# Cross-attention, linear self-attention and routed experts in a perceiver block

A Trainium2 kernel in raw Bass, and a series of changes to it. Each change is traced through the code, then its result is given.

The kernel runs one perceiver block in raw engine programs: layer norm and cross-attention over 8192 keys, then a linear self-attention with RMS-normalised keys and queries, then a router with experts. Most weights and activations are split into a high and a low float32r part, and PE sums three products for each pair. The main loop walks 64 key tiles: PE writes scores into banks 4 and 5, ScalarE keeps them in a ring of 22 slots, and VectorE tracks maxima and subtracts a shift renewed every 16 tiles, while exponents trail 19 steps and value products up to 22 steps behind the scores. SP loads key pairs into two-slot buffers, and Pool makes low parts and the terms of the value-bias row. Every order between engines comes from counting semaphores, because many buffers and all eight PSUM banks serve several phases.

## The inputs

The reference program's inputs, by name, type and shape:

~~~text
x: float32 [1, 512, 512]
ctx_1024: float32 [1, 8192, 512]
L0_xattn_Wq: float32 [512, 512]
L0_xattn_bq: float32 [512]
L0_xattn_Wk: float32 [512, 512]
L0_xattn_bk: float32 [512]
L0_xattn_Wv: float32 [512, 512]
L0_xattn_bv: float32 [512]
L0_xattn_Wo: float32 [512, 512]
L0_xattn_bo: float32 [512]
L0_attn_W_qkv: float32 [512, 1536]
L0_attn_qn_w: float32 [512]
L0_attn_kn_w: float32 [512]
L0_attn_W_out: float32 [512, 512]
L0_attn_b_out: float32 [512]
L0_ffn_Wr: float32 [512, 8]
L0_ffn_router_bias: float32 [8]
L0_ffn_Wg: float32 [4, 512, 256]
L0_ffn_Wu: float32 [4, 512, 256]
L0_ffn_Wd: float32 [4, 256, 512]
L0_ffn_conv_w: float32 [4, 1, 512]
L0_ffn_conv_b: float32 [512]
~~~

## The kernel

This version passes the check below. Parts that the changes do not touch are left out, as marked.

~~~python
from contextlib import ExitStack
import concourse.bass as bass
from concourse import mybir
ALU = mybir.AluOpType
ACT = mybir.ActivationFunctionType
AX = mybir.AxisListType
F32 = mybir.dt.float32
F32R = mybir.dt.float32r
P = 128
D = 512
C = D // P
T = 512
TT = T // P
KEYS = 8192
PK = 2 * P
NP = KEYS // PK
TILES = KEYS // P
SB = 16
NSB = TILES // SB
AHEAD = SB + 6
RING = 22
PB = 4
CNB = 3
HALF = T // 2
SCALE = float(D // 16) ** -0.5
LN_EPS = 1e-5
RMS_EPS = 1e-6
DEN_EPS = 1e-6
TOP_EPS = 1e-9
DH = 32
HG = P // DH
VW = P + HG
# ... lines 33 to 35 left out
LEAD = 3
SUB_LEAD = 8
PAIRED = ((NSB - 1) * SB - 2, NSB * SB - 2)
E = 8
EM = 4
HID = 256
IC = HID // P
M = EM * IC
TAPS = 4
WARM = 10
PAD = TAPS - 1
LOWEST = -3.0e38
ARENA = 184
PIECE = C * HID
PIECES = [("g", 0), ("u", 0), ("g", 1), ("u", 1), ("d", 0), ("g", 2), ("u", 2), ("d", 1), ("g", 3), ("u", 3),
          ("d", 2), ("d", 3)]
COLS = {}
NCOLS = 0
# ... lines 54 to 56 left out
ROWS = {"bo": (0, D), "kn": (D, 2 * D), "b_out": (2 * D, 3 * D), "rb": (3 * D, 3 * D + E)}
NROWS = 3 * D + E
def perceiver_block(nc, x, ctx_t, ctx_n, wq_t, wk_in, wv_in, wo_t, wqkv_in, wout_in, pieces, cols_in, rows_in, out):
    with ExitStack() as stack:
        def sb(name, shape, dt=F32, on=stack):
            return on.enter_context(nc.sbuf_tensor(name, shape, dt))
        def sem(name):
            return stack.enter_context(nc.semaphore(name))
        bank = stack.enter_context(nc.psum_tensor("bank", [P, 8, 512], F32))
# ... lines 66 to 79 left out
        def col(name, i):
            a = COLS[name] + i
            return cols[:, a:a + 1]
        def row(name):
            a, b = ROWS[name]
            return rows[:, a:b]
        def at(kib, name, shape, dt=F32):
            size = 4
            for n in shape[1:]:
                size *= n
            assert kib * 1024 + size <= ARENA * 1024
            return nc.alloc_sbuf_tensor_at(name, shape, dt, offset=base + int(kib * 1024))
        def parts(kib, name, shape):
            size = 4
            for n in shape[1:]:
                size *= n
            return at(kib, name + "_h", shape, F32R), at(kib + size / 1024, name + "_l", shape, F32R)
# ... lines 97 to 105 left out
        qT = parts(112, "qT", [P, C, T])
        qb = at(164, "qb", [P, C, T])
        bv_wo = at(24, "bv_wo", [P, D])
        bv_term = at(26, "bv_term", [P, D])
        y_bias = at(28, "y_bias", [P, D])
        wvo = parts(32, "wvo", [P, C, D])
        qk = parts(144, "qk", [P, C, T])
# ... lines 113 to 125 left out
        def stat(n, width=1):
            return small[:, n * TT:(n + width) * TT]
        block_max, run_max, shift_q, key_bias, biased_max, inv_den = (stat(n) for n in range(6))
        kvmask = at(172.5, "kvmask", [P, VW])
        lower = at(173.25, "lower", [P, E, E])
# ... lines 131 to 179 left out
        cols_loaded = sem("cols_loaded")
        rows_loaded = sem("rows_loaded")
        wq_loaded = [sem(f"wq_loaded{e}") for e in range(C)]
        wk_loaded = sem("wk_loaded")
# ... lines 184 to 187 left out
        piece_ready = sem("piece_ready")
        wq_high = sem("wq_high")
        wq_ready = sem("wq_ready")
        wk_high = sem("wk_high")
        wk_ready = sem("wk_ready")
        wv_high = sem("wv_high")
        wv_ready = sem("wv_ready")
        wo0_high = sem("wo0_high")
        wo0_ready = sem("wo0_ready")
        wo_high = sem("wo_high")
        wo_ready = sem("wo_ready")
        wvo_psum = sem("wvo_psum")
        wvoh_ready = sem("wvoh_ready")
        wvol_ready = sem("wvol_ready")
        bv_step = sem("bv_step")
        bv_term_ready = sem("bv_term_ready")
        bv_psum = sem("bv_psum")
        y_bias_ready = sem("y_bias_ready")
        rawt_loaded = [sem(f"rawt_loaded{b}") for b in range(2)]
        rawn_loaded = [sem(f"rawn_loaded{b}") for b in range(2)]
        w2_loaded = {name: sem(f"w2_{name}_loaded") for name in W2_ORDER}
        w2_high = sem("w2_high")
        w2_ready = sem("w2_ready")
        out_stored = sem("out_stored")
        ident_ready = sem("ident_ready")
        ones_ready = sem("ones_ready")
        pads_ready = sem("pads_ready")
        masks_ready = sem("masks_ready")
        bo_added = sem("bo_added")
        ln_step = sem("ln_step")
        var_ready = sem("var_ready")
# ... lines 219 to 227 left out
        qTl_ready = sem("qTl_ready")
        qb_step = sem("qb_step")
        wr_high = sem("wr_high")
        wr_ready = sem("wr_ready")
        qk_psum = sem("qk_psum")
        qkh_ready = sem("qkh_ready")
        qkl_ready = sem("qkl_ready")
        keyb_psum = sem("keyb_psum")
        init_done = sem("init_done")
        cth_ready = sem("cth_ready")
        ctl_ready = sem("ctl_ready")
        cnh_ready = sem("cnh_ready")
        cnl_ready = sem("cnl_ready")
# ... lines 241 to 302 left out
        def wait(eng, s, n):
            if isinstance(n, int) and n <= 0:
                return
            eng.wait_ge(s, n)
        def products_of(q):
            return (q + 1 + (q in PAIRED)) * C
        block = stack.enter_context(nc.Block())
        @block.sync
        def _(sp):
# ... lines 312 to 319 left out
            for b in range(2):
                sp.dma_start(raw_t[b][:], ctx_t[b]).then_inc(rawt_loaded[b], 16)
            sp.dma_start(rows[:], rows_in.partition_broadcast(P)).then_inc(rows_loaded, 16)
            for b in range(2):
                sp.dma_start(raw_n[b][:], ctx_n[b]).then_inc(rawn_loaded[b], 16)
            for p in range(2, NP + AHEAD // 2):
                if p < NP:
                    sp.wait_ge(ctl_ready, p - 1)
                    sp.dma_start(raw_t[p % 2][:], ctx_t[p]).then_inc(rawt_loaded[p % 2], 16)
                if p == NP + 3:
                    sp.wait_ge(ctl_ready, NP)
                    sp.dma_start(w2_raw["k"][:], wqkv_in[1]).then_inc(w2_loaded["k"], 16)
                if p == NP + 5:
# ... lines 333 to 353 left out
        def _(pool):
# ... lines 355 to 358 left out
            def split_wo(e):
                pool.wait_ge(wo_loaded[e], 16)
                pool.tensor_copy(wo[0][:, e, :], wo_raw[:, e, :]).then_inc(wo_high, 1)
                pool.wait_ge(wo_high, e)
                pool.tensor_tensor(wo[1][:, e, :], wo_raw[:, e, :], wo[0][:, e, :].bitcast(F32), ALU.subtract).then_inc(wo_ready, 1)
            pool.memset(ones[:], 1.0).then_inc(ones_ready, 1)
            for e in range(1, C):
                split_wo(e)
            for e in range(C):
                pool.wait_ge(wq_high, e + 1)
                pool.tensor_tensor(wq[1][:, e, :], wq_raw[:, e, :], wq[0][:, e, :].bitcast(F32), ALU.subtract).then_inc(wq_ready, 1)
            pool.wait_ge(wk_high, 1)
            pool.tensor_tensor(wk[1][:], wk_raw[:], wk[0][:].bitcast(F32), ALU.subtract).then_inc(wk_ready, 1)
            pool.wait_ge(cols_loaded, 16)
            a = COLS["wr"]
            pool.tensor_copy(wr[0][:].rearrange("p c e -> p (c e)"), cols[:, a:a + C * E]).then_inc(wr_high, 1)
            pool.wait_ge(wr_high, 1)
            pool.tensor_tensor(wr[1][:].rearrange("p c e -> p (c e)"), cols[:, a:a + C * E],
                               wr[0][:].rearrange("p c e -> p (c e)").bitcast(F32), ALU.subtract).then_inc(wr_ready, 1)
            pool.wait_ge(wv_ready, C)
            for e in range(C):
                dst = bv_term if e else bv_wo
                if e == 0:
                    pool.wait_ge(wo_loaded[0], 16)
                else:
                    pool.wait_ge(bv_step, 2 * e - 1)
                pool.tensor_scalar(dst[:], wo_raw[:, e, :], col("bv", e), None, ALU.mult).then_inc(bv_step, 1)
                if e:
                    pool.wait_ge(bv_step, 2 * e)
                    pool.tensor_tensor(bv_wo[:], bv_wo[:], bv_term[:], ALU.add).then_inc(bv_step, 1)
            pool.wait_ge(xn_ready, TT)
            pool.wait_ge(y_bias_ready, 1)
            for t in range(TT):
                pool.tensor_tensor(xs[:, t, :], xs[:, t, :], y_bias[:], ALU.add).then_inc(bo_added, 1)
            pool.memset(kvmask[:], 0.0).then_inc(masks_ready, 1)
            pool.memset(lower[:], 0.0).then_inc(masks_ready, 1)
# ... lines 395 to 407 left out
            def low_w2(name, h):
                part = slice(2 * h, 2 * h + 2)
                pool.wait_ge(w2_high, 2 * W2_ORDER.index(name) + h + 1)
                pool.tensor_tensor(w2[name][1][:, part, :], w2_raw[name][:, part, :], w2[name][0][:, part, :].bitcast(F32),
                                   ALU.subtract).then_inc(w2_ready, 1)
            for p in range(NP):
                pool.wait_ge(cnh_ready, p + 1)
                pool.tensor_tensor(cn[p % CNB][1][:], raw_n[p % 2][:], cn[p % CNB][0][:].bitcast(F32),
                                   ALU.subtract).then_inc(cnl_ready, 1)
                if 3 <= p % (SB // 2) < 3 + C and p > SB // 2:
                    n, c = p // (SB // 2), p % (SB // 2) - 3
                    pool.wait_ge(alpha_ready, n)
# ... lines 420 to 427 left out
            def split_piece(n):
                pool.wait_ge(piece_loaded[n % 2], 16 * (n // 2 + 1))
                pool.tensor_copy(piece[n][0][:], piece_raw[n % 2][:]).then_inc(piece_high, 1)
                pool.wait_ge(piece_high, n + 1)
                pool.tensor_tensor(piece[n][1][:], piece_raw[n % 2][:], piece[n][0][:].bitcast(F32),
                                   ALU.subtract).then_inc(piece_ready, 1)
# ... lines 434 to 437 left out
            for t in range(TT):
                pool.tensor_tensor(xs[:, t, :], xs[:, t, :], row("b_out"), ALU.add).then_inc(bout_added, 1)
            pool.wait_ge(v2_psum, TT)
            for n in range(4, 8):
# ... lines 442 to 444 left out
            for n in range(8, 10):
                split_piece(n)
            pool.wait_ge(z_psum, TT)
            for n in range(10, 12):
                split_piece(n)
        def terms_with(e, t):
            return e * TT + t + 1 + 2 * min(TT, IC * (e + 1))
        XT_BANKS = (0, 1, 2, 3)
        Q_BANKS = (0, 1, 2, 3)
        S_BANKS = (4, 5)
        MISC = 7
        WVO_BANKS = (4, 5, 6, 7)
        BV_BANK = 6
        Y_BANKS = (4, 5, 2, 3)
        X1_BANKS = (6, 7, 0, 1)
        KQV_BANKS = (4, 5, 2, 3, 6, 7)
        QT_BANKS = (0, 1)
        KV_BANKS = (2, 3, 4, 5)
        LA_BANKS = (6, 0, 2, 4)
        HEAD_BANKS = (6, 7, 0, 1)
        X2_BANKS = (4, 5, 6, 7)
        MASKS = 2 + 2 * HG + E - 1
        def p_bank(q):
            return (6, 5)[q % 2] if q >= TILES - AHEAD + 4 else 6
        @block.scalar
        def _(act):
            def std_of(n):
                t = n % TT
                act.wait_ge(var_ready, n + 1)
                act.activation(std[:, t:t + 1], var[:, t:t + 1], ACT.Sqrt).then_inc(std_ready, 1)
            def high_xT(n, banks):
                t = n % TT
                act.wait_ge(xnT_psum, n + 1 if n < TT else n + 1 - TT)
                act.copy(xT[0][:, :, t * P:(t + 1) * P],
                         bank[:, banks[t], :].rearrange("p (c t) -> p c t", c=C)).then_inc(xh_ready, 1)
            def apply_of(n):
                t = n % TT
                act.wait_ge(shift_ready, n + 1)
                act.activation(xn[:, t, :], xs[:, t, :], ACT.Identity, bias=shift[:, t:t + 1],
                               scale=rstd[:, t:t + 1]).then_inc(xn_ready, 1)
            def high_wq(e):
                act.wait_ge(wq_loaded[e], 16)
                act.copy(wq[0][:, e, :], wq_raw[:, e, :]).then_inc(wq_high, 1)
            def high_wv(e):
                act.wait_ge(wv_loaded[e], 16)
                act.copy(wv[0][:, e, :], wv_raw[:, e, :]).then_inc(wv_high, 1)
# ... lines 491 to 513 left out
            act.copy(wk[0][:], wk_raw[:]).then_inc(wk_high, 1)
            def high_ct(p):
                act.wait_ge(rawt_loaded[p % 2], 16 * (p // 2 + 1))
                wait(act, s_done, 2 * p - 2)
                act.copy(ct[p % 2][0][:], raw_t[p % 2][:]).then_inc(cth_ready, 1)
            def high_cn(p):
                act.wait_ge(rawn_loaded[p % 2], 16 * (p // 2 + 1))
                if p >= CNB:
                    act.wait_ge(pv_done, products_of(2 * (p - CNB) + 1))
                if p == 0:
                    act.wait_ge(init_done, 1)
                act.copy(cn[p % CNB][0][:], raw_n[p % 2][:]).then_inc(cnh_ready, 1)
            act.wait_ge(cols_loaded, 16)
            for c in range(C):
                act.wait_ge(q_psum, c + 1)
                act.activation(qT[0][:, c, :], bank[:, Q_BANKS[c], :], ACT.Identity, bias=col("bq", c)).then_inc(qTh_ready, 1)
                if c < 2:
                    high_ct(c)
            act.wait_ge(wvo_psum, C)
            for c in range(C):
                act.copy(wvo[0][:, c, :], bank[:, WVO_BANKS[c], :]).then_inc(wvoh_ready, 1)
            for c in range(C):
                act.wait_ge(qk_psum, c + 1)
                act.copy(qk[0][:, c, :], bank[:, Q_BANKS[c], :]).then_inc(qkh_ready, 1)
            def keep(i):
                act.wait_ge(s_done, i + 1)
                act.copy(ring[:, i % RING, :], bank[:, S_BANKS[i % 2], :]).then_inc(kept, 1)
            def exponents(q):
                act.wait_ge(sub_done, q + 1)
                if q >= PB:
                    act.wait_ge(pv_done, products_of(q - PB))
                act.activation(ph[q % PB][:], ring[:, q % RING, :], ACT.Exp, scale=SCALE).then_inc(ph_ready, 1)
                wait(act, den_done, q if p_bank(q) == p_bank(q - 1) else q - 1)
                if p_bank(q) == S_BANKS[1]:
                    act.wait_ge(max_done, TILES)
                act.activation(bank[:, p_bank(q), :], ring[:, q % RING, :], ACT.Exp, scale=SCALE).then_inc(exp_done, 1)
            def spread_shift(n):
                act.wait_ge(shift_psum, n + 1)
                wait(act, sub_done, (n - 1) * SB)
                act.copy(shift_b[n % 2][:], bank[:, MISC, :]).then_inc(shiftb_ready, 1)
            def rescale(n):
                act.wait_ge(alpha_diff, n)
                act.activation(alpha_b[:], alpha_b[:], ACT.Exp, scale=SCALE).then_inc(alpha_ready, 1)
            def high_w2(name, h):
                part = slice(2 * h, 2 * h + 2)
                act.wait_ge(w2_loaded[name], 16)
                if name == "k":
                    act.wait_ge(s_done, TILES)
                act.copy(w2[name][0][:, part, :], w2_raw[name][:, part, :]).then_inc(w2_high, 1)
            for s in range(TILES + AHEAD):
                k = s - AHEAD
                if s % 2 == 0 and 2 <= s // 2 + 1 < NP:
                    high_ct(s // 2 + 1)
                if s % SB == 4 and s > 2 * SB and s // SB <= NSB:
                    rescale(s // SB - 1)
                if 0 <= k + LEAD < TILES:
                    exponents(k + LEAD)
                if s < TILES:
                    keep(s)
                if k % 2 == 0 and 0 <= k // 2 + 2 < NP:
                    high_cn(k // 2 + 2)
                if s % SB == 2 and s > SB and s // SB <= NSB:
                    spread_shift(s // SB - 1)
                if k in W2_HIGH:
                    high_w2(*W2_HIGH[k])
            for c in range(C):
                act.wait_ge(acc_added, (NSB - 1) * C + c + 1)
                act.copy(onT[0][:, c, :], acc[:, c, :]).then_inc(xh_ready, 1)
            for h in range(2):
                high_w2("q", h)
            for h in range(2):
                high_w2("v", h)
            for t in range(TT):
                if t >= 2:
                    high_xT(2 * TT + t - 2, X1_BANKS)
                std_of(TT + t)
                apply_of(TT + t)
            act.wait_ge(w2_ready, 2 * 3)
            def root(t, s):
                act.wait_ge(ms_ready, 2 * t + s + 1)
                act.activation(rms[:, t, s:s + 1], rms[:, t, s:s + 1], ACT.Sqrt).then_inc(rms_ready, 1)
            def square_of(t, s, done):
                act.wait_ge(done, t + 1)
                wait(act, q_ssq, 2 * t + s)
                act.activation(square[:], bank[:, KQV_BANKS[(3 * t + s) % 6], :], ACT.Square,
                               accum_out=ssq[:, t, s:s + 1]).then_inc(q_ssq, 1)
                root(t, s)
            def queries(t):
                act.wait_ge(qsT_psum, t + 1)
                for c in range(C):
                    ins = act.activation(qrT[:, c, t * P:(t + 1) * P], bank[:, QT_BANKS[t % 2], c * P:(c + 1) * P],
                                         ACT.Relu, scale=col("qn", c))
                ins.then_inc(qrT_ready, 1)
            for t in range(TT):
                square_of(t, 0, k2_psum)
                square_of(t, 1, q2_psum)
                act.wait_ge(rrms_ready, 2 * t + 2)
                act.activation(qs[:, t, :], bank[:, KQV_BANKS[(3 * t + 1) % 6], :], ACT.Copy,
                               scale=rrms[:, t, 1:2]).then_inc(qs_ready, 1)
                act.wait_ge(v2_psum, t + 1)
                act.copy(vs[:, t, :, 0:P],
                         bank[:, KQV_BANKS[(3 * t + 2) % 6], :].rearrange("p (c k) -> p c k", c=C)).then_inc(v_ready, 1)
                if t < 2:
                    high_xT(2 * TT + t + 2, X1_BANKS)
# ... lines 618 to 622 left out
            def whole_xT(t):
                act.wait_ge(xl_ready, 4 * TT + t + 1)
                act.copy(xf[:, :, PAD + t * P:PAD + (t + 1) * P],
                         bank[:, X2_BANKS[t], :].rearrange("p (c t) -> p c t", c=C)).then_inc(xf_ready, 1)
# ... lines 627 to 641 left out
            def high_hid(m):
                act.wait_ge(hid_full_ready, m + 1)
                wait(act, down_psum, (m - 2) * TT)
                act.copy(hid[m % 3][0][:], hid_full[m % 2][:]).then_inc(hidh_ready, 1)
# ... lines 646 to 661 left out
        def _(dve):
            lnc = [0]
            def ln_chain(ins):
                ins.then_inc(ln_step, 1)
                lnc[0] += 1
                dve.wait_ge(ln_step, lnc[0])
            def ln_stats(n):
                t = n % TT
                ln_chain(dve.bn_stats(stats[:, t, :], xs[:, t, :]))
                ln_chain(dve.bn_aggr(mv[:, t, :], stats[:, t, :]))
                dve.tensor_scalar(var[:, t:t + 1], mv[:, t, 1:2], LN_EPS, None, ALU.add).then_inc(var_ready, 1)
            def ln_scale(n):
                t = n % TT
                dve.wait_ge(std_ready, n + 1)
                ln_chain(dve.reciprocal(rstd[:, t:t + 1], std[:, t:t + 1]))
                dve.tensor_scalar(shift[:, t:t + 1], mv[:, t, 0:1], rstd[:, t:t + 1], -1.0, ALU.mult,
                                  ALU.mult).then_inc(shift_ready, 1)
            def low_xT(n, banks):
                t = n % TT
                dve.wait_ge(xh_ready, n + 1)
                dve.tensor_tensor(xT[1][:, :, t * P:(t + 1) * P],
                                  bank[:, banks[t], :].rearrange("p (c t) -> p c t", c=C),
                                  xT[0][:, :, t * P:(t + 1) * P].bitcast(F32), ALU.subtract).then_inc(xl_ready, 1)
            def first_stats(t):
                dve.wait_ge(x_loaded[t], 16)
                ln_stats(t)
            def low_wv(e):
                dve.wait_ge(wv_high, e + 1)
                dve.tensor_tensor(wv[1][:, e, :], wv_raw[:, e, :], wv[0][:, e, :].bitcast(F32), ALU.subtract).then_inc(wv_ready, 1)
# ... lines 691 to 704 left out
            ln_scale(3)
            low_xT(1, XT_BANKS)
            low_xT(2, XT_BANKS)
            low_xT(3, XT_BANKS)
            def low_ct(p):
                dve.wait_ge(cth_ready, p + 1)
                dve.tensor_tensor(ct[p % 2][1][:], raw_t[p % 2][:], ct[p % 2][0][:].bitcast(F32),
                                  ALU.subtract).then_inc(ctl_ready, 1)
            dve.wait_ge(cols_loaded, 16)
            for c in range(C):
                dve.wait_ge(qTh_ready, c + 1)
                dve.tensor_scalar(qb[:, c, :], bank[:, Q_BANKS[c], :], col("bq", c), col("bk", c), ALU.add,
                                  ALU.mult).then_inc(qb_step, 1)
                dve.scalar_tensor_tensor(out=qT[1][:, c, :], in0=bank[:, Q_BANKS[c], :], scalar=col("bq", c),
                                         in1=qT[0][:, c, :].bitcast(F32), op0=ALU.add, op1=ALU.subtract).then_inc(qTl_ready, 1)
                if c < 2:
                    low_ct(c)
            for c in range(C):
                dve.wait_ge(wvoh_ready, c + 1)
                dve.tensor_tensor(wvo[1][:, c, :], bank[:, WVO_BANKS[c], :], wvo[0][:, c, :].bitcast(F32),
                                  ALU.subtract).then_inc(wvol_ready, 1)
            dve.wait_ge(qb_step, C)
            dve.tensor_tensor(qb[:, 0:2, :], qb[:, 0:2, :], qb[:, 2:4, :], ALU.add).then_inc(qb_step, 1)
            dve.wait_ge(qb_step, C + 1)
            dve.tensor_tensor(qb[:, 0, :], qb[:, 0, :], qb[:, 1, :], ALU.add).then_inc(qb_step, 1)
            for c in range(C):
                dve.wait_ge(qkh_ready, c + 1)
                dve.tensor_tensor(qk[1][:, c, :], bank[:, Q_BANKS[c], :], qk[0][:, c, :].bitcast(F32),
                                  ALU.subtract).then_inc(qkl_ready, 1)
            dve.wait_ge(bv_psum, 1)
            dve.wait_ge(rows_loaded, 16)
            dve.tensor_tensor(y_bias[:], row("bo"), bank[:, BV_BANK, :], ALU.add).then_inc(y_bias_ready, 1)
            dve.wait_ge(keyb_psum, 1)
            dve.tensor_copy(key_bias[:], bank[:, MISC, 0:TT]).then_inc(init_done, 1)
            dve.memset(run_max[:], LOWEST).then_inc(init_done, 1)
            dve.wait_ge(init_done, 2)
            def low_on(c):
                dve.wait_ge(xh_ready, TT + c + 1)
                dve.tensor_tensor(onT[1][:, c, :], acc[:, c, :], onT[0][:, c, :].bitcast(F32),
                                  ALU.subtract).then_inc(xl_ready, 1)
            def peak(i):
                n, first = i // SB, i % SB == 0
                dve.wait_ge(kept, i + 1)
                if first:
                    dve.tensor_copy(top[n % 2][:], bank[:, S_BANKS[i % 2], :]).then_inc(max_done, 1)
                else:
                    dve.wait_ge(max_done, i)
                    dve.tensor_tensor(top[n % 2][:], top[n % 2][:], bank[:, S_BANKS[i % 2], :],
                                      ALU.max).then_inc(max_done, 1)
            def new_shift(n):
                dve.wait_ge(top_psum, n + 1)
                dve.reduce_max(block_max[:], bank[:, MISC, :].rearrange("p (t k) -> p t k", t=TT),
                               AX.X).then_inc(top_step, 1)
                dve.wait_ge(top_step, 4 * n + 1)
                dve.tensor_tensor(biased_max[:], block_max[:], key_bias[:], ALU.add).then_inc(top_step, 1)
                dve.wait_ge(top_step, 4 * n + 2)
                dve.tensor_tensor(run_max[:], run_max[:], biased_max[:], ALU.max).then_inc(top_step, 1)
                dve.wait_ge(top_step, 4 * n + 3)
                wait(dve, shift_psum, n)
                dve.tensor_tensor(shift_q[:], run_max[:], key_bias[:], ALU.subtract).then_inc(top_step, 1)
            def shrink(n):
                dve.wait_ge(shiftb_ready, n + 1)
                wait(dve, acc_scaled, (n - 1) * C)
                dve.tensor_tensor(alpha_b[:], shift_b[(n - 1) % 2][:], shift_b[n % 2][:],
                                  ALU.subtract).then_inc(alpha_diff, 1)
            def lower_by_shift(q):
                dve.wait_ge(shiftb_ready, q // SB + 1)
                dve.wait_ge(kept, q + 1)
                dve.tensor_tensor(ring[:, q % RING, :], ring[:, q % RING, :], shift_b[q // SB % 2][:],
                                  ALU.subtract).then_inc(sub_done, 1)
# ... lines 775 to 781 left out
            def add_den(q):
# ... lines 783 to 787 left out
                if q % SB == 0:
                    dve.wait_ge(alpha_ready, n)
                    dve.tensor_tensor(psum_keys[:], psum_keys[:], alpha_b[:], ALU.mult).then_inc(den_step, 1)
                    dve.wait_ge(den_step, n)
                dve.tensor_tensor(psum_keys[:], psum_keys[:], bank[:, p_bank(q), :], ALU.add).then_inc(den_done, 1)
            def add_acc(n, c):
                last = (n + 1) * SB - 1
# ... lines 795 to 800 left out
                else:
                    dve.wait_ge(acc_scaled, (n - 1) * C + c + 1)
                    dve.tensor_tensor(acc[:, c, :], acc[:, c, :], bank[:, c, :], ALU.add).then_inc(acc_added, 1)
            def lowered_by(k):
                n = (k + LEAD) // SB
                if n != NSB - 2 or k + LEAD < 0:
                    return min(k + LEAD + 1, TILES)
                twice = n * SB + 2 * (k + LEAD - n * SB) + 2
                return min((n + 1) * SB, max(k + LEAD + 1, min(k + SUB_LEAD, twice)))
            lowered = 0
            for s in range(TILES + AHEAD - LEAD + 1):
                k = s - AHEAD
                if k > 0 and k % SB == 0:
                    for c in range(C):
                        add_acc(k // SB - 1, c)
                while lowered < lowered_by(k):
                    lower_by_shift(lowered)
                    lowered += 1
                if 0 <= k + LEAD - 1 < TILES:
                    low_p(k + LEAD - 1)
                    add_den(k + LEAD - 1)
                if s % 2 == 0 and 2 <= s // 2 + 1 < NP:
                    low_ct(s // 2 + 1)
                if s % SB == 0 and s > 0 and s // SB <= NSB:
                    new_shift(s // SB - 1)
                if s % SB == 3 and s > 2 * SB and s // SB <= NSB:
                    shrink(s // SB - 1)
                if s < TILES:
                    peak(s)
            dve.wait_ge(den_psum, 1)
            dve.reciprocal(inv_den[:], bank[:, MISC, 0:TT]).then_inc(inv_ready, 1)
            for c in range(C):
                add_acc(NSB - 1, c)
                if c > 0:
                    low_on(c - 1)
            low_on(C - 1)
            dve.wait_ge(inv_ready, 1)
            dve.wait_ge(bo_added, TT)
            for t in range(TT):
                dve.wait_ge(y_psum, t + 1)
                dve.scalar_tensor_tensor(out=xs[:, t, :], in0=bank[:, Y_BANKS[t], :], scalar=inv_den[:, t:t + 1],
                                         in1=xs[:, t, :], op0=ALU.mult, op1=ALU.add).then_inc(x1_ready, 1)
                if t == 2:
                    low_xT(2 * TT, X1_BANKS)
                dve.wait_ge(x1_ready, t + 1)
# ... lines 846 to 848 left out
            def over_rms(t, s):
                n = 2 * t + s
                dve.wait_ge(q_ssq, n + 1)
                dve.tensor_scalar(rms[:, t, s:s + 1], ssq[:, t, s:s + 1], 1.0 / D, RMS_EPS, ALU.mult,
                                  ALU.add).then_inc(ms_ready, 1)
                dve.wait_ge(rms_ready, n + 1)
                dve.reciprocal(rrms[:, t, s:s + 1], rms[:, t, s:s + 1]).then_inc(rrms_ready, 1)
            for t in range(TT):
                over_rms(t, 0)
                dve.wait_ge(rrms_ready, 2 * t + 1)
                dve.scalar_tensor_tensor(out=ks[:, t, :], in0=bank[:, KQV_BANKS[3 * t % 6], :], scalar=rrms[:, t, 0:1],
                                         in1=row("kn"), op0=ALU.mult, op1=ALU.mult).then_inc(kw_ready, 1)
                dve.wait_ge(kw_ready, t + 1)
                dve.tensor_scalar(ks[:, t, :], ks[:, t, :], 0.0, None, ALU.max).then_inc(k_ready, 1)
# ... lines 863 to 869 left out
            for t in range(TT):
                dve.wait_ge(la_psum, t + 1)
                la = bank[:, LA_BANKS[t]:LA_BANKS[t] + 2, 0:2 * VW].rearrange("p b (g w) -> p b g w", g=2)
                dve.tensor_scalar(norm[:, t].rearrange("p (b g) h -> p b g h", b=2), la[:, :, :, P:VW], DEN_EPS, None,
                                  ALU.add).then_inc(norm_ready, 1)
                dve.wait_ge(norm_ready, t + 1)
                dve.reciprocal(rnorm[:, t], norm[:, t]).then_inc(rnorm_ready, 1)
# ... lines 877 to 885 left out
            for t in range(TT):
                dve.wait_ge(z_psum, t + 1)
                dve.wait_ge(bout_added, t + 1)
                dve.tensor_tensor(xs[:, t, :], xs[:, t, :], bank[:, HEAD_BANKS[t], :], ALU.add).then_inc(x2_ready, 1)
                dve.wait_ge(x2_ready, t + 1)
                ln_stats(2 * TT + t)
# ... lines 892 to 900 left out
            def route(ins):
                ins.then_inc(route_step, 1)
                rc[0] += 1
                dve.wait_ge(route_step, rc[0])
            def router():
# ... lines 906 to 908 left out
                rc[0] += 1
                route(dve.tensor_tensor(biased[:], scores, row("rb").unsqueeze(1).to_broadcast([P, TT, E]), ALU.add))
                for t in range(TT):
                    mine = biased[:, t, :].unsqueeze(2).to_broadcast([P, E, E])
# ... lines 913 to 916 left out
                route(dve.tensor_tensor(tied[:], tied[:], lower[:].unsqueeze(1).to_broadcast([P, TT, E, E]), ALU.mult))
                route(dve.tensor_tensor(above[:], above[:], tied[:], ALU.add))
                route(dve.reduce_sum(rank[:], above[:], AX.X))
                route(dve.scalar_tensor_tensor(out=gate[:], in0=rank[:], scalar=1.5, in1=sig[:], op0=ALU.is_lt, op1=ALU.mult))
                route(dve.reduce_sum(gsum[:], gate[:], AX.X))
                route(dve.tensor_scalar(gsum[:], gsum[:], TOP_EPS, None, ALU.add))
                route(dve.reciprocal(grec[:], gsum[:]))
                dve.tensor_tensor(cw[:], gate[:], grec[:].unsqueeze(2).to_broadcast([P, TT, E]), ALU.mult).then_inc(cw_ready, 1)
                dve.wait_ge(cw_ready, 1)
                route(dve.tensor_tensor(cw_id[:], cw[:, :, 4], cw[:, :, 6], ALU.add))
            def experts(m):
                dve.wait_ge(silu_ready, m + 1)
                dve.wait_ge(u_psum, m + 1)
                wait(dve, hid_ready, m - 1)
                dve.tensor_tensor(hid_full[m % 2][:], act_g[m % 2][:], bank[:, 2 + m % 2, :], ALU.mult).then_inc(hid_full_ready, 1)
            def low_hid(m):
                dve.wait_ge(hidh_ready, m + 1)
                dve.tensor_tensor(hid[m % 3][1][:], hid_full[m % 2][:], hid[m % 3][0][:].bitcast(F32),
                                  ALU.subtract).then_inc(hid_ready, 1)
# ... lines 936 to 947 left out
            def add_expert(e):
                for t in range(TT):
                    dve.wait_ge(down_psum, (e * IC + IC - 1) * TT + t + 1)
                    add_term(t, bank[:, 4 + t, :], cw[:, t, e:e + 1])
            convc = [0]
            def conv_chain(ins):
                ins.then_inc(conv_step, 1)
                convc[0] += 1
                dve.wait_ge(conv_step, convc[0])
# ... lines 957 to 973 left out
                    def tap(j):
                        return cols[:, COLS["conv_w"] + c * TAPS + j:COLS["conv_w"] + c * TAPS + j + 1]
# ... lines 976 to 987 left out
            for t in range(TT):
                dve.wait_ge(down_psum, (M - 1) * TT + t + 1)
                wait(dve, xs_added, last_term[t])
                dve.scalar_tensor_tensor(out=xs[:, t, :], in0=bank[:, 4 + t, :], scalar=cw[:, t, EM - 1:EM],
                                         in1=xs[:, t, :], op0=ALU.mult, op1=ALU.add).then_inc(out_ready, 1)
        @block.tensor
        def _(pe):
            def transpose_tile(src, t, dst):
                for c in range(C):
                    ins = pe.transpose(bank[:, dst, c * P:(c + 1) * P], src[:, t, c * P:(c + 1) * P], ident[:])
                return ins
            def project(dst, lhs, rhs, starts=True, stops=True, cols=slice(0, 512), rows=slice(0, P)):
                n = len(lhs)
                for c in range(n):
                    (a_h, a_l), (b_h, b_l) = lhs[c], rhs[c]
                    for k, (a, b) in enumerate(((a_h, b_h), (a_h, b_l), (a_l, b_h))):
                        ins = pe.matmul(bank[rows, dst, cols], a, b, start=(starts and c == 0 and k == 0),
                                        stop=(stops and c == n - 1 and k == 2))
                return ins
            def cut(w, c, a, b):
                return w[0][:, c, a:b], w[1][:, c, a:b]
            pe.wait_ge(ident_ready, 2)
            def warm(products):
                for n in range(products):
                    pe.matmul(bank[:, 7, 0:P], ident[:], ident[:], start=True, stop=True)
            warm(WARM)
            def transpose_x(t):
                pe.wait_ge(xn_ready, t + 1)
                transpose_tile(xn, t, XT_BANKS[t]).then_inc(xnT_psum, 1)
            def fold_part(e, c):
                ins = project(WVO_BANKS[c], [cut(wv, e, c * P, (c + 1) * P)], [cut(wo, e, 0, D)], starts=(e == 0),
                              stops=(e == C - 1))
                if e == C - 1:
                    ins.then_inc(wvo_psum, 1)
# ... lines 1022 to 1045 left out
            def scores(i):
                j = i % 2
                pe.wait_ge(ctl_ready, i // 2 + 1)
                if i == 0:
                    pe.wait_ge(wvol_ready, C)
                    pe.wait_ge(qkl_ready, 1)
                wait(pe, max_done, i - 1)
                dst = S_BANKS[j]
                for c in range(C):
                    if i == 0 and c > 0:
                        pe.wait_ge(qkl_ready, c + 1)
                    keys = slice(j * P, (j + 1) * P)
                    pe.matmul(bank[:, dst, :], ct[i // 2 % 2][0][:, c, keys], qk[0][:, c, :], start=(c == 0), stop=False)
                    pe.matmul(bank[:, dst, :], ct[i // 2 % 2][0][:, c, keys], qk[1][:, c, :], start=False, stop=False)
                    ins = pe.matmul(bank[:, dst, :], ct[i // 2 % 2][1][:, c, keys], qk[0][:, c, :], start=False,
                                    stop=(c == C - 1))
                ins.then_inc(s_done, 1)
# ... lines 1063 to 1069 left out
            def values(q):
                pe.wait_ge(cnl_ready, q // 2 + 1)
                pe.wait_ge(pl_ready, q + 1)
                for c in range(C):
                    if q % SB == 0 and q > 0:
                        pe.wait_ge(acc_added, (q // SB - 1) * C + c + 1)
                    ins = weighted(q, c)
                    ins.then_inc(pv_done, 1)
            def transpose_top(n):
                pe.wait_ge(max_done, (n + 1) * SB)
                if n == 0:
                    pe.wait_ge(init_done, 1)
                else:
                    pe.wait_ge(shiftb_ready, n)
                transpose_tile(top[n % 2][:].unsqueeze(1), 0, MISC).then_inc(top_psum, 1)
            def transpose_shift(n):
                pe.wait_ge(top_step, 4 * (n + 1))
                for t in range(TT):
                    ins = pe.transpose(bank[:, MISC, t * P:(t + 1) * P], shift_q[:, t:t + 1].to_broadcast([P, P]), ident[:])
                ins.then_inc(shift_psum, 1)
            def paired(q, c):
                weighted(q, c).then_inc(pv_done, 1)
                weighted(q + 1, c).then_inc(pv_done, 1)
            for s in range(TILES + AHEAD - 2):
                k = s - AHEAD
                if s < TILES:
                    scores(s)
                if s == 0:
                    pe.wait_ge(qb_step, C + 2)
                    pe.wait_ge(ones_ready, 1)
                    for n in range(TT):
                        ins = pe.matmul(bank[:, MISC, n:n + 1], qb[:, 0, n * P:(n + 1) * P], ones[:], start=True, stop=True)
                    ins.then_inc(keyb_psum, 1)
                if s == 1:
                    pe.wait_ge(bv_step, 2 * C - 1)
                    pe.matmul(bank[:, BV_BANK, :], ones[:].to_broadcast([P, P]), bv_wo[:], start=True,
                              stop=True).then_inc(bv_psum, 1)
                if s % SB == 0 and s > 0 and s // SB <= NSB:
                    transpose_top(s // SB - 1)
                if s % SB == 2 and s > SB and s // SB <= NSB:
                    transpose_shift(s // SB - 1)
                if k in PAIRED:
                    pe.wait_ge(cnl_ready, k // 2 + 1)
                    pe.wait_ge(pl_ready, k + 2)
                    for c in range(C):
                        paired(k, c)
                elif k >= 0 and k - 1 not in PAIRED:
                    values(k)
            pe.wait_ge(cnl_ready, NP)
            pe.wait_ge(pl_ready, TILES)
            for c in range(C):
                weighted(TILES - 2, c).then_inc(pv_done, 1)
                weighted(TILES - 1, c).then_inc(pv_done, 1)
                if c == 0:
                    pe.wait_ge(den_done, TILES)
                    pe.wait_ge(shiftb_ready, NSB)
                    for t in range(TT):
                        ins = pe.matmul(bank[:, MISC, t:t + 1], psum_keys[:, t * P:(t + 1) * P], ones[:], start=True, stop=True)
                    ins.then_inc(den_psum, 1)
            def transpose_x1(t):
                pe.wait_ge(xn_ready, TT + t + 1)
                transpose_tile(xn, t, X1_BANKS[t]).then_inc(xnT_psum, 1)
            def sum_out(t, c):
                return project(Y_BANKS[t], [cut(onT, c, t * P, (t + 1) * P)], [cut(wvo, c, 0, D)], starts=(c == 0),
                               stops=(c == C - 1))
            for t in range(TT):
                if t == 0:
                    pe.wait_ge(xl_ready, TT + 1)
                if Y_BANKS[t] < C:
                    pe.wait_ge(acc_added, (NSB - 1) * C + Y_BANKS[t] + 1)
                sum_out(t, 0)
            for t in range(TT):
# ... lines 1142 to 1156 left out
            for t in range(TT):
                pe.wait_ge(xl_ready, 2 * TT + t + 1)
                for s, (w, done) in enumerate(((w2["k"], k2_psum), (w2["q"], q2_psum), (w2["v"], v2_psum))):
# ... lines 1160 to 1164 left out
                    if n >= 6:
                        pe.wait_ge((kw_ready, qs_ready, v_ready)[s], t - 1)
                    project(KQV_BANKS[n % 6], [cut(xT, c, t * P, (t + 1) * P) for c in range(C)],
                            [cut(w, c, 0, D) for c in range(C)]).then_inc(done, 1)
                if t < 2:
# ... lines 1170 to 1196 left out
            def transpose_heads(t):
                pe.wait_ge(heads_ready, t + 1)
                transpose_tile(heads, t, HEAD_BANKS[t]).then_inc(xnT_psum, 1)
            def transpose_x2(t):
                pe.wait_ge(xn_ready, 2 * TT + t + 1)
                transpose_tile(xn, t, X2_BANKS[t]).then_inc(xnT_psum, 1)
# ... lines 1203 to 1221 left out
            def expert(kind, e, chunks):
                return [w[:].rearrange("p (c n) -> p c n", c=chunks) for w in piece[order[kind, e]]]
# ... lines 1224 to 1284 left out
def kernel(x, ctx_1024, L0_xattn_Wq, L0_xattn_bq, L0_xattn_Wk, L0_xattn_bk, L0_xattn_Wv, L0_xattn_bv, L0_xattn_Wo,
# ... lines 1286 to 1290 left out
    def on_partitions(w):
        w = np.asarray(w)
        return np.ascontiguousarray(w.reshape(-1, P, w.shape[-1]).transpose(1, 0, 2))
    def column(v):
        return np.asarray(v).reshape(-1, P).T
# ... lines 1296 to 1318 left out
    args = {name: nc.dram_tensor(name, a.shape, mybir.dt.from_np(a.dtype), kind="ExternalInput").ap()
            for name, a in arrays.items()}
    out = nc.dram_tensor("out", (TT, P, D), F32, kind="ExternalOutput").ap()
# ... lines 1322 to 1325 left out
~~~

## The check

Each version is built for the chip and then run in the instruction-level simulator with its race detector on. The run must end, and the outputs must be finite and agree with the reference within bounds. A version can fail by a data race (a PSUM bank conflict among them), a semaphore race, a deadlock, NaN or inf, wrong values, a read of memory that it has not written, or a refusal by the build. The simulator fills memory that was never written with NaN and refuses most reads of bytes that still belong to an earlier tile.

## Change 1, to the kernel above

This one passes the check and is taken as given; some later changes start from it.

~~~diff
--- before.py
+++ after.py
@@ -200,6 +200,7 @@
         wvoh_ready = sem("wvoh_ready")
         wvol_ready = sem("wvol_ready")
         bv_step = sem("bv_step")
+        run_cleared = sem("run_cleared")
         bv_term_ready = sem("bv_term_ready")
         bv_psum = sem("bv_psum")
         y_bias_ready = sem("y_bias_ready")
@@ -376,6 +377,7 @@
             pool.tensor_tensor(wr[1][:].rearrange("p c e -> p (c e)"), cols[:, a:a + C * E],
                                wr[0][:].rearrange("p c e -> p (c e)").bitcast(F32), ALU.subtract).then_inc(wr_ready, 1)
             pool.wait_ge(wv_ready, C)
+            pool.wait_ge(ctl_ready, 2)
             for e in range(C):
                 dst = bv_term if e else bv_wo
                 if e == 0:
@@ -527,8 +529,8 @@
             for c in range(C):
                 act.wait_ge(q_psum, c + 1)
                 act.activation(qT[0][:, c, :], bank[:, Q_BANKS[c], :], ACT.Identity, bias=col("bq", c)).then_inc(qTh_ready, 1)
-                if c < 2:
-                    high_ct(c)
+                if c in (1, 2):
+                    high_ct(c - 1)
             act.wait_ge(wvo_psum, C)
             for c in range(C):
                 act.copy(wvo[0][:, c, :], bank[:, WVO_BANKS[c], :]).then_inc(wvoh_ready, 1)
@@ -568,12 +570,12 @@
                     rescale(s // SB - 1)
                 if 0 <= k + LEAD < TILES:
                     exponents(k + LEAD)
+                if s % SB == 2 and s > SB and s // SB <= NSB:
+                    spread_shift(s // SB - 1)
                 if s < TILES:
                     keep(s)
                 if k % 2 == 0 and 0 <= k // 2 + 2 < NP:
                     high_cn(k // 2 + 2)
-                if s % SB == 2 and s > SB and s // SB <= NSB:
-                    spread_shift(s // SB - 1)
                 if k in W2_HIGH:
                     high_w2(*W2_HIGH[k])
             for c in range(C):
@@ -717,27 +719,28 @@
                                   ALU.mult).then_inc(qb_step, 1)
                 dve.scalar_tensor_tensor(out=qT[1][:, c, :], in0=bank[:, Q_BANKS[c], :], scalar=col("bq", c),
                                          in1=qT[0][:, c, :].bitcast(F32), op0=ALU.add, op1=ALU.subtract).then_inc(qTl_ready, 1)
-                if c < 2:
-                    low_ct(c)
             for c in range(C):
                 dve.wait_ge(wvoh_ready, c + 1)
                 dve.tensor_tensor(wvo[1][:, c, :], bank[:, WVO_BANKS[c], :], wvo[0][:, c, :].bitcast(F32),
                                   ALU.subtract).then_inc(wvol_ready, 1)
-            dve.wait_ge(qb_step, C)
-            dve.tensor_tensor(qb[:, 0:2, :], qb[:, 0:2, :], qb[:, 2:4, :], ALU.add).then_inc(qb_step, 1)
-            dve.wait_ge(qb_step, C + 1)
-            dve.tensor_tensor(qb[:, 0, :], qb[:, 0, :], qb[:, 1, :], ALU.add).then_inc(qb_step, 1)
+            for n in range(2):
+                low_ct(n)
             for c in range(C):
                 dve.wait_ge(qkh_ready, c + 1)
                 dve.tensor_tensor(qk[1][:, c, :], bank[:, Q_BANKS[c], :], qk[0][:, c, :].bitcast(F32),
                                   ALU.subtract).then_inc(qkl_ready, 1)
-            dve.wait_ge(bv_psum, 1)
-            dve.wait_ge(rows_loaded, 16)
-            dve.tensor_tensor(y_bias[:], row("bo"), bank[:, BV_BANK, :], ALU.add).then_inc(y_bias_ready, 1)
-            dve.wait_ge(keyb_psum, 1)
-            dve.tensor_copy(key_bias[:], bank[:, MISC, 0:TT]).then_inc(init_done, 1)
-            dve.memset(run_max[:], LOWEST).then_inc(init_done, 1)
-            dve.wait_ge(init_done, 2)
+            dve.memset(run_max[:], LOWEST).then_inc(run_cleared, 1)
+            def sum_key_terms():
+                dve.wait_ge(qb_step, C)
+                dve.tensor_tensor(qb[:, 0:2, :], qb[:, 0:2, :], qb[:, 2:4, :], ALU.add).then_inc(qb_step, 1)
+                dve.wait_ge(qb_step, C + 1)
+                dve.tensor_tensor(qb[:, 0, :], qb[:, 0, :], qb[:, 1, :], ALU.add).then_inc(qb_step, 1)
+            def biases():
+                dve.wait_ge(keyb_psum, 1)
+                dve.tensor_copy(key_bias[:], bank[:, MISC, 0:TT]).then_inc(init_done, 1)
+                dve.wait_ge(bv_psum, 1)
+                dve.wait_ge(rows_loaded, 16)
+                dve.tensor_tensor(y_bias[:], row("bo"), bank[:, BV_BANK, :], ALU.add).then_inc(y_bias_ready, 1)
             def low_on(c):
                 dve.wait_ge(xh_ready, TT + c + 1)
                 dve.tensor_tensor(onT[1][:, c, :], acc[:, c, :], onT[0][:, c, :].bitcast(F32),
@@ -827,6 +830,10 @@
                     shrink(s // SB - 1)
                 if s < TILES:
                     peak(s)
+                if s == 1:
+                    sum_key_terms()
+                if s == 8:
+                    biases()
             dve.wait_ge(den_psum, 1)
             dve.reciprocal(inv_den[:], bank[:, MISC, 0:TT]).then_inc(inv_ready, 1)
             for c in range(C):
@@ -1094,13 +1101,13 @@
                 k = s - AHEAD
                 if s < TILES:
                     scores(s)
-                if s == 0:
+                if s == 4:
                     pe.wait_ge(qb_step, C + 2)
                     pe.wait_ge(ones_ready, 1)
                     for n in range(TT):
                         ins = pe.matmul(bank[:, MISC, n:n + 1], qb[:, 0, n * P:(n + 1) * P], ones[:], start=True, stop=True)
                     ins.then_inc(keyb_psum, 1)
-                if s == 1:
+                if s == 6:
                     pe.wait_ge(bv_step, 2 * C - 1)
                     pe.matmul(bank[:, BV_BANK, :], ones[:].to_broadcast([P, P]), bv_wo[:], start=True,
                               stop=True).then_inc(bv_psum, 1)
~~~

## Change 2, on top of change 1

~~~diff
--- before.py
+++ after.py
@@ -377,7 +377,6 @@
             pool.tensor_tensor(wr[1][:].rearrange("p c e -> p (c e)"), cols[:, a:a + C * E],
                                wr[0][:].rearrange("p c e -> p (c e)").bitcast(F32), ALU.subtract).then_inc(wr_ready, 1)
             pool.wait_ge(wv_ready, C)
-            pool.wait_ge(ctl_ready, 2)
             for e in range(C):
                 dst = bv_term if e else bv_wo
                 if e == 0:
@@ -756,6 +755,9 @@
                                       ALU.max).then_inc(max_done, 1)
             def new_shift(n):
                 dve.wait_ge(top_psum, n + 1)
+                if n == 0:
+                    dve.wait_ge(run_cleared, 1)
+                    dve.wait_ge(init_done, 1)
                 dve.reduce_max(block_max[:], bank[:, MISC, :].rearrange("p (t k) -> p t k", t=TT),
                                AX.X).then_inc(top_step, 1)
                 dve.wait_ge(top_step, 4 * n + 1)
~~~

The change drops Pool's wait on `ctl_ready` before the `bv_wo` loop and makes `new_shift(0)` wait on `run_cleared` and `init_done`. Two things are to be checked: whether every earlier access to the bytes of `bv_wo` and `bv_term` has ended by the time Pool writes them, and whether both waits in `new_shift(0)` are met by increments that do not depend on it.

`bv_wo` fills 24 to 26 KiB and `bv_term` 26 to 28, next to `y_bias` at 28. Pool reaches the loop behind its own subtractions from `wq_raw` and `wk_raw`, which waited for `wq_high` and `wk_high`, behind the wait on `wr_high` that its own later copy raises, and behind `pool.wait_ge(wv_ready, C)`. Each of those four increments is a `low_wv(e)` that had waited for `high_wv(e)`, so both readers of each of these raw weights are done. `low_ct(0)` and `low_ct(1)`, which `ctl_ready` 2 stood for, use `ct` and `raw_t`; the first kernel, which passes, starts this loop with no wait on them. Inside the loop `bv_term` is rewritten only at `2 * e - 1`, when the add that read it has finished, and PE reads `bv_wo` at 7.

`run_cleared` is raised by the memset ahead of the loop, `init_done` by the `key_bias` copy at `s == 8`. That copy waits for `keyb_psum`, which PE raises at `s == 4` after `qb_step` 6, completed by `sum_key_terms()` at `s == 1`. `new_shift(0)` is issued at s = 16 on the same queue, so both counts of 1 come from instructions ahead of it.

Verdict: it passes the check.

Result: the version passed the check.

## Change 3, to the kernel above

~~~diff
--- before.py
+++ after.py
@@ -527,8 +527,8 @@
             for c in range(C):
                 act.wait_ge(q_psum, c + 1)
                 act.activation(qT[0][:, c, :], bank[:, Q_BANKS[c], :], ACT.Identity, bias=col("bq", c)).then_inc(qTh_ready, 1)
-                if c < 2:
-                    high_ct(c)
+                if c in (1, 2):
+                    high_ct(c - 1)
             act.wait_ge(wvo_psum, C)
             for c in range(C):
                 act.copy(wvo[0][:, c, :], bank[:, WVO_BANKS[c], :]).then_inc(wvoh_ready, 1)
@@ -568,6 +568,8 @@
                     rescale(s // SB - 1)
                 if 0 <= k + LEAD < TILES:
                     exponents(k + LEAD)
+                if s % SB == 2 and s > SB and s // SB <= NSB:
+                    spread_shift(s // SB - 1)
                 if s < TILES:
                     keep(s)
                 if k % 2 == 0 and 0 <= k // 2 + 2 < NP:
~~~

The change issues `high_ct(0)` and `high_ct(1)` one `qT` chunk later and adds a `spread_shift` call ahead of `keep(s)` in the ScalarE loop. Two things are to be checked: whether VectorE's `low_ct` waits on `cth_ready` can be met with ScalarE's new order, and whether each count of `shiftb_ready` matches the block of `shift_b` that its waiters use.

ScalarE issues `high_ct(0)` behind `q_psum` 2 and `high_ct(1)` behind `q_psum` 3. Each also waits for SP's `rawt_loaded`; the `s_done` counts are -2 and 0 and are skipped. These waits name nothing that `low_ct` raises, so `cth_ready` reaches 1 and 2.

At s = 18 the same condition stands twice, so `spread_shift(0)` runs before `keep(18)` and again after `high_cn(0)`. Both copies write `shift_b[0]`, both wait for `shift_psum` 1, and the `sub_done` count of -16 is skipped. Between them ScalarE waits for `s_done` 19, `rawn_loaded` and `init_done`. PE issues `scores(18)` ahead of `transpose_shift(0)`, so none of these follows the first copy. The Trainium skill (ScalarE page) has back-to-back activations overlap. The second write races with the first, though both carry the same values and that alone would not harm a chip.

The doubled count is a second fault: two blocks raise `shiftb_ready` to 4, so `lower_by_shift(48)` can pass before block 3 is spread. That is s = 67; the double write at s = 18 is met first.

Verdict: it fails with a data race.

Result: the version failed with a data race.

~~~text
RaceCondition: Single-core race (core 0)
WRITE(shift_b0_98) without proper synchronization with prior op WRITE(shift_b0_98) which is Activation instruction #64, but this WRITE is only synchronized with Activation instructions through #61.
Prior Instruction I-757 : ACT TensorCopy wait:S[shift_psum]>=1 out=[dt.float32@shift_b0_98_set:[[512, 128], [1, 512]]] in=[dt.float32@bank_set+3584:[[4096, 128], [1, 512]]]  update:S[shiftb_ready]++1
Current Instruction I-764 : ACT TensorCopy wait:S[shift_psum]>=1 out=[dt.float32@shift_b0_98_set:[[512, 128], [1, 512]]] in=[dt.float32@bank_set+3584:[[4096, 128], [1, 512]]]  update:S[shiftb_ready]++1
~~~

## Change 4, on top of change 1

~~~diff
--- before.py
+++ after.py
@@ -529,8 +529,8 @@
             for c in range(C):
                 act.wait_ge(q_psum, c + 1)
                 act.activation(qT[0][:, c, :], bank[:, Q_BANKS[c], :], ACT.Identity, bias=col("bq", c)).then_inc(qTh_ready, 1)
-                if c in (1, 2):
-                    high_ct(c - 1)
+                if c < 2:
+                    high_ct(c)
             act.wait_ge(wvo_psum, C)
             for c in range(C):
                 act.copy(wvo[0][:, c, :], bank[:, WVO_BANKS[c], :]).then_inc(wvoh_ready, 1)
@@ -570,12 +570,12 @@
                     rescale(s // SB - 1)
                 if 0 <= k + LEAD < TILES:
                     exponents(k + LEAD)
-                if s % SB == 2 and s > SB and s // SB <= NSB:
-                    spread_shift(s // SB - 1)
                 if s < TILES:
                     keep(s)
                 if k % 2 == 0 and 0 <= k // 2 + 2 < NP:
                     high_cn(k // 2 + 2)
+                if s % SB == 2 and s > SB and s // SB <= NSB:
+                    spread_shift(s // SB - 1)
                 if k in W2_HIGH:
                     high_w2(*W2_HIGH[k])
             for c in range(C):
~~~

The change issues `high_ct(0)` and `high_ct(1)` one `qT` chunk earlier and moves `spread_shift` behind `keep(s)` and `high_cn` in the ScalarE loop. Two things are to be checked: whether `high_cn(0)`, behind its wait on `init_done`, writes only bytes whose earlier readers have finished, and whether `keep`, `high_cn` and `spread_shift` can each have their waits met in this order.

`init_done` has one source, the `key_bias` copy in `biases()` at `s == 8`. It follows `keyb_psum`, which PE raises at `s == 4` after reading `qb`. `high_cn(0)` is issued at s = 18, where k = -4, behind `keep(18)` and `s_done` 19. `scores(18)` waited for `max_done` 17, so VectorE is through `peak(16)`, well past `biases()`. The Trainium skill (TensorE page) has matmuls complete in program order, so the `bv_wo` product of `s == 6` is over too. The setup reads of `qb` and `bv_wo` precede the write.

At s = 18 the order is `keep(18)`, `high_cn(0)`, `spread_shift(0)`. `scores(18)` needs `peak(16)`, hence `keep(16)`, already issued. `shift_psum` 1 comes from `transpose_shift(0)`, issued after `scores(18)` and waiting for `top_step` 4, which `new_shift(0)` supplies at s = 16. The first waiter on `shiftb_ready`, `lower_by_shift(0)`, comes at VectorE's s = 19. At s = 34, 50 and 66 `high_cn` waits for `pv_done` 48, 112 and 176, which PE's steps 33, 49 and 65 supply. Each wait rests on earlier work.

Verdict: it passes the check.

Result: the version passed the check.
